# A change to a kernel

A Trainium2 kernel in raw Bass. Each change is traced through the code before it is run; then its result is given, and at the end why.

## The inputs

The reference program's inputs, by name, type and shape:

~~~text
x: float32 [32, 112, 256]
ctx_1024: float32 [32, 375, 256]
L0_attn_Wq: float32 [256, 256]
L0_attn_bq: float32 [256]
L0_attn_Wk: float32 [256, 256]
L0_attn_bk: float32 [256]
L0_attn_Wv: float32 [256, 256]
L0_attn_bv: float32 [256]
L0_attn_Wo: float32 [256, 256]
L0_attn_bo: float32 [256]
L0_xattn_Wq: float32 [256, 256]
L0_xattn_bq: float32 [256]
L0_xattn_Wk: float32 [256, 256]
L0_xattn_bk: float32 [256]
L0_xattn_Wv: float32 [256, 256]
L0_xattn_bv: float32 [256]
L0_xattn_Wo: float32 [256, 256]
L0_xattn_bo: float32 [256]
L0_ffn_w_gate: float32 [768, 256]
L0_ffn_w_up: float32 [768, 256]
L0_ffn_w_down: float32 [256, 768]
~~~

## The kernel

This version passes the check below. Parts that the changes do not touch are left out, as marked.

~~~python
from contextlib import ExitStack
import numpy as np
import concourse.bass as bass
from concourse import mybir
F32 = mybir.dt.float32
F32R = mybir.dt.float32r
BF16 = mybir.dt.bfloat16
I16 = mybir.dt.int16
U16 = mybir.dt.uint16
ALU = mybir.AluOpType
ACT = mybir.ActivationFunctionType
AX = mybir.AxisListType
B, L, S, D = 32, 112, 375, 256
H, HD = 16, 16
P = 128
KT = D // P
OCT, QUAD = 8, 4
# ... lines 18 to 23 left out
NSH = len(SHIFTED)
NBH = len(BY_HEAD)
QW = QUAD * L
HALF_ROWS = QUAD * HD
BANK = 512
SCALE = HD ** -0.5
EPS = 1e-5
F = 768
FT = F // P
GT = 4 * L
NG = B * L // GT
QBLK = 32
QMAX = 2.0 ** 15 - 1.0
WMAX = 2.0 ** 3 - 1.0
TINY = 1e-12
# ... lines 39 to 55 left out
WORK_OF = {use: bank for bank, uses in enumerate(WORK_USES) for use, _ in uses}
SLOT_OF = {unit: slot for slot, uses in enumerate(SLOT_USES) for unit, _ in uses}
# ... lines 58 to 65 left out
class Batch:
    def __init__(self, pair, off):
        self.pair, self.off = pair, off
        self.par = off % 2
        self.looped = not isinstance(pair, int)
# ... lines 71 to 88 left out
        return sum(1 for _ in before(WORK_USES[WORK_OF[use]], use, self.off))
    def fills(self, use):
# ... lines 91 to 100 left out
def wait(eng, sem, value):
    if isinstance(value, int) and value <= 0:
        return
    eng.wait_ge(sem, value)
def decoder(nc, a, out, x2_dram):
    with ExitStack() as persist:
        def keep(name, shape, dt=F32):
            return persist.enter_context(nc.sbuf_tensor(name, shape, dt))
        ident = keep("ident", [P, P])
        x2T_all = keep("x2T_all", [P, KT, B * L])
        xmax_all = keep("xmax_all", [P, B])
        wT = {n: [keep(f"{n}T_{p}", [P, KT, F], F32R) for p in ("hi", "lo")] for n in ("w_up", "w_gate")}
# ... lines 113 to 120 stand in the diff
        def sb(name, shape, dt=F32):
            return ctx.enter_context(nc.sbuf_tensor(name, shape, dt))
        self.a = a
        self.const_ld = ctx.enter_context(nc.semaphore("const_ld"))
        self.cleared = ctx.enter_context(nc.semaphore("alibi_cleared"))
        names = ("aWq", "aWk", "aWv", "aWo", "xWq", "xWk", "xWv", "xWo")
        early = {"xWk": 0, "xWv": KT * D}
        w = {n: sb(n, [P, KT, D]) for n in names if n not in early}
        for n, at in early.items():
            w[n] = x2T_all[:, 0, at:at + KT * D].rearrange("p (k n) -> p k n", k=KT)
        split = {n: [sb(f"{n}_{p}", [P, KT, D], F32R) for p in ("hi", "lo")] for n in ("xWk", "xWv")}
        bcol = {n: sb(n, [P, KT]) for n in ("abq", "abk", "abv", "xbq", "xbk")}
        brow = {n: sb(n, [P, D]) for n in ("abo", "xbv", "xbo")}
        mask8 = sb("mask8", [P, OCT])
        mask4 = sb("mask4", [P, QUAD])
        even_odd = sb("even_odd", [P, 2])
        sel_raw = x2T_all[:, 1, 0:QW]
        sel = sb("sel", [P, QW], F32R)
        alibi_l = sb("alibi_l", [P, L], BF16)
        alibi_r = sb("alibi_r", [P, KT, QW], BF16)
        columns = {"abq": "a_bq", "abk": "a_bk", "abv": "a_bv", "xbq": "x_bq", "xbk": "x_bk"}
        rows = {"abo": "a_bo", "xbv": "x_bv", "xbo": "x_bo"}
        N_CONST = len(names) + len(columns) + len(rows) + 8
        self.w, self.split, self.bcol, self.brow, self.early = w, split, bcol, brow, early
        self.mask8, self.mask4, self.even_odd, self.sel_raw, self.sel = mask8, mask4, even_odd, sel_raw, sel
        self.alibi_l, self.alibi_r = alibi_l, alibi_r
        self.names, self.columns, self.rows = names, columns, rows
        self.LOADED = 16 * N_CONST
    def load_weights(self, eng, names):
        for n in names:
            eng.dma_start(self.w[n] if n in self.early else self.w[n][:],
                          self.a[n].rearrange("(k p) n -> p k n", p=P)).then_inc(self.const_ld, 16)
    def load_columns(self, eng):
        for n, src in self.columns.items():
            eng.dma_start(self.bcol[n][:], self.a[src].rearrange("(m p) -> p m", p=P),
                          allow_slow_non_contiguous=True).then_inc(self.const_ld, 16)
    def load_rows(self, eng):
        for n, src in self.rows.items():
            eng.dma_start(self.brow[n][:], self.a[src].rearrange("(o n) -> o n", o=1).broadcast_to([P, D]))\
                .then_inc(self.const_ld, 16)
        for dst, src in ((self.mask8, "mask8"), (self.even_odd, "even_odd")):
            eng.dma_start(dst[:], self.a[src]).then_inc(self.const_ld, 16)
        for q in range(2):
            eng.dma_start(self.sel_raw[HALF_ROWS * q:HALF_ROWS * (q + 1)], self.a["sel"][0:HALF_ROWS, 0:QW])\
                .then_inc(self.const_ld, 16)
    def clear_alibi(self, pool):
        pool.memset(self.alibi_l[:], 0.0).then_inc(self.cleared, 1)
        pool.memset(self.alibi_r[:], 0.0).then_inc(self.cleared, 1)
    def load_alibi(self, eng):
        eng.wait_ge(self.cleared, 2)
        terms = self.a["alibi_r"].rearrange("r (t q n) -> r t q n", t=KT, q=2)
        for q in range(2):
# ... lines 173 to 263 stand in the diff
        def sem(name):
            return ctx.enter_context(nc.semaphore(name))
        w, split, bcol, brow = constants.w, constants.split, constants.bcol, constants.brow
        mask8, mask4, even_odd, sel_raw, sel = constants.mask8, constants.mask4, constants.even_odd, constants.sel_raw, constants.sel
        alibi_l, alibi_r, const_ld = constants.alibi_l, constants.alibi_r, constants.const_ld
        half = sb("half", [P, 1])
        warm = sb("warm", [P, 2])
        x_in = [sb(f"x_in{p}", [L, D]) for p in range(2)]
        ctx_in = [sb(f"ctx_in{p}", [C, NC, D]) for p in range(2)]
        ctxT = [sb(f"ctxT_{p}", [P, KT, SP], F32R) for p in ("hi", "lo")]
        KxT = [[sb(f"KxT{q}_{p}", [P, KT, S], F32R) for p in ("hi", "lo")] for q in range(2)]
        Vx = [sb(f"Vx{p}", [C, NC, D]) for p in range(2)]
# ... lines 276 to 312 left out
        score = [ctx.enter_context(nc.psum_tensor(f"score{p}", [P, 2, BANK], F32)) for p in range(2)]
# ... lines 314 to 336 left out
        x_dram, ctx_dram = a["x"], a["ctx"]
        def iterations(eng, step):
            for i in range(FIRST, LOOP_FROM):
                step(*stages(0, i))
            with eng.Fori(0, LOOP_PAIRS) as r:
                step(*stages(r, LOOP_FROM))
# ... lines 343 to 348 stand in the diff
                bank = WORK_OF[use]
                if n.exists() and (bank not in latest or n.first_fills(use) > latest[bank][0].first_fills(latest[bank][1])):
                    latest[bank] = (n, use)
            return latest.items()
        def wait_fill(eng, *uses):
            for bank, (n, use) in latest_of_banks(uses):
                eng.wait_ge(filled[bank], n.fills(use) + 1)
        def wait_drain(eng, *uses):
            for bank, (n, use) in latest_of_banks(uses):
                eng.wait_ge(drained[bank], n.fills(use) + 1)
        block = ctx.enter_context(nc.Block())
        @block.sync
        def _(sp):
            def load_x(n):
                wait(sp, xb_done, n.back(2).times(1, 1))
                sp.dma_start(x_in[n.par][:], x_dram[bass.ds(n.times(1), 1)].rearrange("o l d -> (o l) d"))\
                    .then_inc(x_ld[n.par], 16)
            def load_ctx(n):
                wait_fill(sp, (n.back(2), "ctxT1"))
                sp.dma_start(ctx_in[n.par][:],
                             ctx_dram[bass.ds(n.times(1), 1)].rearrange("o (c s) d -> s (o c) d", c=NC))\
                    .then_inc(ctx_ld[n.par], 16)
            def save_x2(n):
                sp.wait_ge(x2_done, n.times(1, 1))
                sp.dma_start(x2_dram[bass.ds(n.times(1), 1)].rearrange("o l d -> (o l) d"), x2[:])\
                    .then_inc(x2_saved, 16)
            def step(n0, n1, n2, n3, n4, n5, n6):
                if n3:
# ... lines 377 to 388 stand in the diff
                pool.memset(ctxT[h][:, :, S:SP].bitcast(F32), 0.0).then_inc(consts, 1)
            pool.memset(xmax_all[:], 0.0).then_inc(consts, 1)
            pool.wait_ge(const_ld, constants.LOADED)
# ... lines 392 to 394 left out
            def block_diagonal(dst, src, t, done):
                for h in range(2):
                    ins = pool.tensor_tensor(
                        dst[h][:, t],
                        src[h][:, t:t + 1, :].bitcast(F32).broadcast_to([P, QUAD, L]),
                        mask4[:].rearrange("p (h o) -> p h o", o=1).broadcast_to([P, QUAD, L]), ALU.mult)
                ins.then_inc(done, 1)
            def diagonal_keys(n, t):
                if t == 0:
                    wait_drain(pool, (n, "Ks"))
                wait(pool, scores_s, n.back(1).times(KT, t + 1))
                block_diagonal(Kbd, Ks, t, kbd_done)
            def diagonal_queries(n, t):
                if t == 0:
                    wait_drain(pool, (n, "Qx"))
                wait(pool, scores_c, n.back(1).times(NU, NC * (t + 1)))
# ... lines 411 to 422 left out
            def step(n0, n1, n2, n3, n4, n5, n6):
# ... lines 424 to 435 left out
                    add_output_bias(n5)
                if n4:
                    inverse_root(n4, 0)
# ... lines 439 to 444 stand in the diff
                act.activation(split[n][0][:], w[n], ACT.Copy).then_inc(consts, 1)
            act.activation(sel[:], sel_raw, ACT.Copy).then_inc(consts, 1)
            def exp_self(n, t):
                act.wait_ge(nmax_s_done, n.times(KT, t + 1))
                wait_fill(act, (n.back(1), f"PT{2 * t + 1}"))
                wait(act, rz_s, n.back(1).times(KT, t + 1))
                slot = SLOT_OF[f"S{t}"]
                for h in range(OCT):
                    g = OCT * t + h
                    ins = act.activation(Ps[:, g, :], score[slot][0:L, h // QUAD, (h % QUAD) * L:(h % QUAD + 1) * L],
                                         ACT.Exp, bias=nmax_s[:, g:g + 1], accum_out=Zs[:, g:g + 1])
                ins.then_inc(exp_s, 1)
            def exp_by_head(n, u):
                i = BY_HEAD.index(u)
                act.wait_ge(nmax_h_done, n.times(NBH, i + 1))
                wait(act, av_done, n.times(NU, u - 1))
# ... lines 461 to 466 left out
            def exp_shifted(n, u):
                act.wait_ge(shifted, n.shifts(SHIFTED.index(u) + 1))
                wait(act, av_done, n.times(NU, u - 1))
                act.activation(Px[u % 2][:].rearrange("s (q h) l -> s q (h l)", q=2),
                               score[SLOT_OF[f"C{u}"]][0:C, :, 0:QW], ACT.Exp).then_inc(exp_c, 1)
            def copy_max(n, u):
                i = SHIFTED.index(u)
                act.wait_ge(nmaxT_done, n.shifts(i + 1))
                wait(act, shifted, n.shifts(i - 1))
                act.activation(nmaxT[(n.par * NSH + i) % 2][:, 0:C], maxT[:, 0:C], ACT.Copy).then_inc(nmaxT_copied, 1)
# ... lines 477 to 482 left out
            def hi_queries_self(n):
                wait(act, scores_s, n.back(1).times(KT, KT))
                hi_with_bias(n, "Qs", Qs[0], bcol["abq"], qs_hi)
            def hi_keys_self(n):
                wait(act, kbd_done, n.back(1).times(KT, KT))
                hi_with_bias(n, "Ks", Ks[0], bcol["abk"], ks_hi)
            def hi_queries_cross(n):
                wait(act, qbd_done, n.back(1).times(KT, KT))
                hi_with_bias(n, "Qx", Qx[0], bcol["xbq"], qx_hi)
            def drain_copy(n, use, dst, rows_, cols, readers):
                b = WORK_OF[use]
                wait_fill(act, (n, use), *((n.back(1), r) for r in readers))
                act.activation(dst, work[b][0:rows_, 0:cols], ACT.Copy).then_inc(drained[b], 1)
# ... lines 496 to 505 left out
            def copy_values_self(n):
                drain_copy(n, "Vs", Vs[:], L, D, ("AVs1",))
            def copy_probs(n, j):
                drain_copy(n, f"PT{j}", PsT[:, QUAD * j:QUAD * (j + 1), :].rearrange("k h q -> k (h q)"), L, QW,
                           (f"AVs{j // 2}",))
            def even_self(n, t):
                use = f"AVs{t}"
                wait_fill(act, (n, use))
                wait(act, sum_s, n.back(1).times(KT, t + 1))
                act.activation(evenT[:, t, :], work[WORK_OF[use]][:, 0:L], ACT.Copy,
                               scale=even_odd[:, 0:1]).then_inc(even_s, 1)
            def even_cross(n):
                act.wait_ge(av_done, n.times(NU, NU))
                wait(act, oxT_done, n.back(1).times(1, 1))
                act.activation(evenX[:], outX[:, :, 0:L], ACT.Copy, scale=even_odd[:, 0:1]).then_inc(even_x, 1)
            def hi_context(n, k):
# ... lines 522 to 524 left out
                act.activation(ctxT[0][:, k, 0:S], work[WORK_OF[use]][:, 0:S], ACT.Copy).then_inc(ctx_hi, 1)
            def hi_keys_cross(n, m):
                use = f"K{m}"
                wait_fill(act, (n, use))
                wait(act, scores_c, n.back(2).times(NU, NC * (m + 1)))
                act.activation(KxT[n.par][0][:, m, :], work[WORK_OF[use]][:, 0:S], ACT.Identity,
                               bias=bcol["xbk"][:, m:m + 1]).then_inc(kx_hi, 1)
            def step(n0, n1, n2, n3, n4, n5, n6):
# ... lines 533 to 552 left out
                    hi_queries_self(n5)
                if n3:
                    hi_queries_cross(n3)
                if n4:
                    exp_self(n4, 1)
                if n3:
                    hi_keys_cross(n3, 1)
                if n2:
                    copy_max(n2, 5)
                if n4:
                    hi_context(n4, 0)
                if n2:
                    exp_shifted(n2, 5)
                if n4:
                    copy_probs(n4, 2)
                    copy_probs(n4, 3)
                    even_self(n4, 0)
                if n3:
# ... lines 571 to 576 stand in the diff
                    even_cross(n2)
                if n1:
                    copy_x2T(n1)
                if n4:
                    even_self(n4, 1)
                if n3:
                    exp_by_head(n3, 1)
                if n4:
# ... lines 585 to 590 stand in the diff
        @block.vector
        def _(dve):
            dve.wait_ge(const_ld, constants.LOADED)
            for n in ("aWq", "xWq"):
                dve.tensor_scalar(w[n][:], w[n][:], SCALE, None, ALU.mult).then_inc(consts, 1)
            for n in ("abq", "xbq"):
                dve.tensor_scalar(bcol[n][:], bcol[n][:], SCALE, None, ALU.mult).then_inc(consts, 1)
            dve.wait_ge(consts, 13)
            for n in ("xWk", "xWv"):
                dve.tensor_tensor(split[n][1][:], w[n], split[n][0][:].bitcast(F32), ALU.subtract)\
                    .then_inc(consts, 1)
            dve.tensor_copy(x1T[:], bcol["abv"][:].rearrange("p (k o) -> p k o", o=1).broadcast_to([P, KT, L]))\
                .then_inc(bv_spread, 1)
            dve.wait_ge(bv_product, 1)
            dve.tensor_tensor(brow["abo"][0:L, :], work[0][0:L, 0:D], brow["abo"][0:L, :], ALU.add)\
                .then_inc(bo_folded, 1)
            def sum_cross(n, u):
                p = u % 2
                dve.wait_ge(exp_c, n.times(NU, u + 1))
                dve.tensor_reduce(Zc[p][:], Px[p][:], AX.X, ALU.add).then_inc(z_c, 1)
            def reciprocal_cross(n, u):
                if u in BY_HEAD:
                    dve.wait_ge(exp_c, n.times(NU, u + 1))
                else:
                    dve.wait_ge(z_c, n.shifts(SHIFTED.index(u) + 1))
                dve.reciprocal(rZc[u % 2][:], Zc[u % 2][:]).then_inc(rz_c, 1)
# ... lines 617 to 625 left out
            def max_cross(n, u):
                dve.wait_ge(scores_c, n.times(NU, u + 1))
                if u in BY_HEAD:
                    i = BY_HEAD.index(u)
                    wait(dve, exp_c, n.exps(i - 2))
                    dst, done = nmax_h[(n.par * NBH + i) % 2][:].rearrange("s (q h) -> s q h", q=2), nmax_h_done
                else:
                    i = SHIFTED.index(u)
                    wait(dve, nmaxT_done, n.shifts(i - 1))
                    dst, done = of_halves(nmax_c[(n.par * NSH + i) % 2]), nmax_c_done
                dve.tensor_reduce(dst,
                                  score[SLOT_OF[f"C{u}"]][0:C, :, 0:QW].rearrange("s q (h l) -> s q h l", h=QUAD),
                                  AX.X, ALU.max, negate=True).then_inc(done, 1)
            def max_self(n, t):
                dve.wait_ge(scores_s, n.times(KT, t + 1))
                wait(dve, exp_s, n.back(1).times(KT, t + 1))
                dve.tensor_reduce(nmax_s[:, OCT * t:OCT * (t + 1)].rearrange("s (q h) -> s q h", q=2),
                                  score[SLOT_OF[f"S{t}"]][0:L, :, 0:QW].rearrange("s q (h l) -> s q h l", h=QUAD),
                                  AX.X, ALU.max, negate=True).then_inc(nmax_s_done, 1)
            def lo_with_bias(n, use, dst, hi, bias, hi_sem):
# ... lines 646 to 651 left out
            def lo_context(n, k):
                b = WORK_OF[f"ctxT{k}"]
                dve.wait_ge(ctx_hi, n.times(KT, k + 1))
                dve.tensor_tensor(ctxT[1][:, k, 0:S], work[b][:, 0:S], ctxT[0][:, k, 0:S].bitcast(F32),
                                  ALU.subtract).then_inc(drained[b], 1)
# ... lines 657 to 668 left out
            def reciprocal_self(n, t):
                dve.wait_ge(exp_s, n.times(KT, t + 1))
                h = slice(OCT * t, OCT * (t + 1))
                dve.reciprocal(rZs[:, h], Zs[:, h]).then_inc(rz_s, 1)
# ... lines 673 to 678 left out
            def pick_self(n, t):
                dve.wait_ge(even_s, n.times(KT, t + 1))
                dve.scalar_tensor_tensor(sumT[:, t, :], work[WORK_OF[f"AVs{t}"]][:, L:2 * L], even_odd[:, 1:2],
                                         evenT[:, t, :], ALU.mult, ALU.add).then_inc(sum_s, 1)
# ... lines 683 to 688 left out
            def pick_cross(n):
                dve.wait_ge(even_x, n.times(1, 1))
                wait_fill(dve, (n.back(1), "Ox"))
                dve.scalar_tensor_tensor(OxT[:], outX[:, :, L:2 * L], even_odd[:, 1:2], evenX[:],
                                         ALU.mult, ALU.add).then_inc(oxT_done, 1)
            def residual(n, k):
# ... lines 695 to 698 left out
                dve.tensor_tensor(sum_[:], work[b][0:L, 0:D], add[:], ALU.add).then_inc(drained[b], 1)
# ... lines 700 to 709 left out
            def norm_self(n):
                dve.wait_ge(rstd_done[0], n.times(1, 1))
                wait_fill(dve, (n.back(1), "x1T"))
                wait(dve, x1b_done, n.back(1).times(1, 1))
                dve.tensor_scalar(x1[:], r1[:], mv[0][:, 0:1], rstd[0][:, 0:1], ALU.subtract, ALU.mult)\
                    .then_inc(x1_done, 1)
            def norm_cross(n):
                dve.wait_ge(rstd_done[1], n.times(1, 1))
                wait_fill(dve, (n.back(1), "x2T"))
                wait(dve, x2_saved, n.times(16))
                wait(dve, xmax_done, n.times(1))
                dve.tensor_scalar(x2[:], r2[:], mv[1][:, 0:1], rstd[1][:, 0:1], ALU.subtract, ALU.mult)\
                    .then_inc(x2_done, 1)
            def largest(n):
                dve.wait_ge(x2_done, n.times(1, 1))
                dve.tensor_reduce(xmax_all[0:L, bass.ds(n.times(1), 1)], x2[:], AX.X, ALU.max,
                                  apply_absolute_value=True).then_inc(xmax_done, 1)
            def step(n0, n1, n2, n3, n4, n5, n6):
# ... lines 728 to 749 left out
                    normalise_values(n2, 5)
                if n4:
                    divide_self(n4, 0)
                    lo_context(n4, 1)
# ... lines 754 to 759 stand in the diff
                    reciprocal_cross(n3, 0)
                if n4:
                    divide_self(n4, 1)
                if n2:
                    pick_cross(n2)
                if n3:
# ... lines 766 to 771 stand in the diff
                if n3:
                    max_cross(n3, 2)
                if n2:
                    residual(n2, 1)
# ... lines 776 to 788 left out
                    mean_variance(n4, 0)
                    values_with_bias(n4, 1)
                    add_eps(n4, 0)
                if n3:
# ... lines 793 to 798 stand in the diff
                    normalise_values(n3, 2)
                    max_cross(n3, 4)
                    sum_cross(n3, 3)
                if n6:
                    lo_with_bias(n6, "Ks", Ks[1], Ks[0], bcol["abk"], ks_hi)
                if n3:
                    reciprocal_cross(n3, 3)
                if n2:
# ... lines 807 to 829 stand in the diff
                ins = pe.matmul(work[0][0:L, 0:D], x1T[:, k, :], w["aWo"][:, k, :], start=(k == 0), stop=(k == KT - 1))
            ins.then_inc(bv_product, 1)
            pe.wait_ge(bo_folded, 1)
            def fill(n, use, *sources):
                bank = WORK_OF[use]
                wait_drain(pe, *((n, s) for s in sources if WORK_OF[s] != bank))
                wait(pe, drained[bank], n.fills(use))
                return work[bank]
            def wait_slot(n, unit):
                last, batch = next(before(SLOT_USES[SLOT_OF[unit]], unit, n.off), (None, None))
                if last is not None:
                    old = Batch(n.pair, batch)
                    kind, u = last[0], int(last[1:])
                    wait(pe, *((exp_s, old.times(KT, u + 1)) if kind == "S" else (exp_c, old.times(NU, u + 1))))
            def three(dst, lhs, rhs, first, last):
                pe.matmul(dst, lhs[0], rhs[0], start=first, stop=False)
                pe.matmul(dst, lhs[0], rhs[1], start=False, stop=False)
                return pe.matmul(dst, lhs[1], rhs[0], start=False, stop=last)
            def row_halves(dst, lhs, rhs, t, cols, first):
                for i, (a, b) in enumerate(((0, 0), (0, 1), (1, 0))):
                    for q in range(2):
                        rows = slice(HALF_ROWS * q, HALF_ROWS * (q + 1))
# ... lines 852 to 888 left out
            def self_scores(n, t):
# ... lines 890 to 892 left out
                dst = score[SLOT_OF[f"S{t}"]][0:L]
                for q in range(2):
                    rows = slice(HALF_ROWS * q, HALF_ROWS * (q + 1))
                    pe.matmul(dst[:, q, 0:QW], alibi_l[rows], alibi_r[rows, t], start=True, stop=False)
                row_halves(dst, Qs, Kbd, t, slice(0, L), False).then_inc(scores_s, 1)
# ... lines 898 to 905 left out
            def transpose_max(n, u):
                i = SHIFTED.index(u)
                pe.wait_ge(nmax_c_done, n.shifts(i + 1))
                wait(pe, nmaxT_copied, n.shifts(i))
                pe.transpose(maxT[:, 0:C], nmax_c[(n.par * NSH + i) % 2][:], ident[0:C, 0:C]).then_inc(nmaxT_done, 1)
            def shift(n, u):
                i = SHIFTED.index(u)
                pe.wait_ge(nmaxT_copied, n.shifts(i + 1))
                for q in range(2):
                    rows = slice(HALF_ROWS * q, HALF_ROWS * (q + 1))
# ... lines 916 to 918 left out
            def cross_values(n, u):
                t, c = divmod(u, NC)
                pe.wait_ge(vn_done, n.times(NU, u + 1))
                if u == 0:
                    wait(pe, oxT_done, n.times(1))
# ... lines 924 to 950 left out
            def transpose_probs(n, j):
# ... lines 952 to 954 left out
                for h in range(QUAD):
                    ins = pe.transpose(b[0:L, h * L:(h + 1) * L], Ps[:, QUAD * j + h, :], ident[0:L, 0:L])
                ins.then_inc(filled[WORK_OF[use]], 1)
            def self_values(n, t):
# ... lines 959 to 961 left out
                pe.transpose(b[:, 2 * L:3 * L], rZrep[:, t].rearrange("q h e -> q (h e)"), ident[0:L, 0:L])
# ... lines 963 to 967 left out
            def step(n0, n1, n2, n3, n4, n5, n6):
                if n1:
                    transpose_x2(n1)
                if n4:
# ... lines 972 to 977 stand in the diff
                if n3:
                    cross_values(n3, 0)
                    cross_scores(n3, 2)
# ... lines 981 to 1004 left out
                if n6:
                    project_T(n6, "Ks", w["aWk"], xT, "xT")
# ... lines 1007 to 1012 left out
                if n6:
                    project_T(n6, "Qs", w["aWq"], xT, "xT")
                if n4:
                    project_T(n4, "Qx", w["xWq"], x1T, "x1T")
                if n3:
                    cross_values(n3, 3)
                    cross_scores(n3, 5)
# ... lines 1020 to 1025 stand in the diff
                    transpose_max(n3, 5)
                if n4:
                    cross_scores(n4, 0)
                if n3:
# ... lines 1030 to 1045 left out
def feed_forward(nc, out, x2_dram, ident, x2T_all, xmax_all, wT, w_down):
    with ExitStack() as keep:
        def sb(name, shape, dt=F32):
            return keep.enter_context(nc.sbuf_tensor(name, shape, dt))
# ... lines 1050 to 1061 left out
class GlobalMax:
    def __init__(self, ctx, nc, name, ones, ident, bank):
        self.ones, self.ident, self.bank = ones, ident, bank
        self.diag = ctx.enter_context(nc.sbuf_tensor(f"{name}_diag", [P, P], F32))
        self.col = ctx.enter_context(nc.sbuf_tensor(f"{name}_col", [P, 1], F32))
        self.top = ctx.enter_context(nc.sbuf_tensor(f"{name}_top", [P, 1], F32))
        self.col_done = ctx.enter_context(nc.semaphore(f"{name}_col_done"))
        self.diag_done = ctx.enter_context(nc.semaphore(f"{name}_diag_done"))
        self.spread = ctx.enter_context(nc.semaphore(f"{name}_spread"))
        self.top_done = ctx.enter_context(nc.semaphore(f"{name}_top_done"))
# ... lines 1072 to 1074 left out
    def spread_out(self, dve, maxima):
        dve.tensor_reduce(self.col[:], maxima, AX.X, ALU.max).then_inc(self.col_done, 1)
        dve.wait_ge(self.col_done, 1)
        dve.tensor_scalar(self.diag[:], self.ident[:], self.col[:, 0:1], None, ALU.mult).then_inc(self.diag_done, 1)
    def gather(self, dve):
        dve.wait_ge(self.spread, 1)
        dve.tensor_reduce(self.top[:], self.bank, AX.X, ALU.max).then_inc(self.top_done, 1)
        dve.wait_ge(self.top_done, 1)
    def tensor(self, pe):
        pe.wait_ge(self.diag_done, 1)
        pe.matmul(self.bank, self.ones[:], self.diag[:], start=True, stop=True).then_inc(self.spread, 1)
HG = FT // 2
# ... lines 1087 to 1099 left out
class Steps:
    def __init__(self, dve, sem):
        self.dve, self.sem, self.count = dve, sem, 0
# ... lines 1103 to 1111 left out
def gate_and_up(nc, x2T_all, xmax_all, w_gate, w_up, w_down, wd, ident, ones, U, up_q, xh, tiny):
    GATE, UP, HIDDEN = 0, 1, 2
    N = HG * GT
    N_FILLS = 2 * KT
    with ExitStack() as ctx:
        def sb(name, shape, dt=F32):
            return ctx.enter_context(nc.sbuf_tensor(name, shape, dt))
        def sem(name):
            return ctx.enter_context(nc.semaphore(name))
# ... lines 1121 to 1129 left out
        bank = [ctx.enter_context(nc.psum_tensor(f"gbank{h}", [P, HG, BANK], F32)) for h in range(2)]
# ... lines 1131 to 1134 left out
        turned, hi_done, lo_done = sem("d_turned"), sem("d_hi_done"), sem("d_lo_done")
# ... lines 1136 to 1143 left out
        block = ctx.enter_context(nc.Block())
# ... lines 1145 to 1149 left out
        def _(pool):
            pool.memset(ones[:], 1.0).then_inc(ones_done, 1)
            def up_parts(g, p):
                pool.wait_ge(product, g * 2 + (NH - 2))
                pool.tensor_copy(xh[p][0][:], xpart(x2T_all, g, 0))
                pool.tensor_copy(xh[p][1][:], xpart(x2T_all, g, 1)).then_inc(up_parts_done, 1)
            def up_step(g, p, last):
                if not last:
                    up_parts(g + 1, 1 - p)
            over_groups(pool, up_step)
        @block.scalar
        def _(act):
            def parts(stage, g, p):
                wait(act, product, g * 2 + (stage * NH - 2))
                act.activation(xh[p][0][:], xpart(x2T_all, g, 0), ACT.Copy)
                act.activation(xh[p][1][:], xpart(x2T_all, g, 1), ACT.Copy).then_inc(x_parts, 1)
            def store_gate(g, h):
                act.wait_ge(product, g * 2 + (h + 1))
                act.activation(half_of(U, g, h), bank[h][:, :, 0:GT], ACT.Copy).then_inc(gate_stored, 1)
# ... lines 1169 to 1176 left out
            def down_high(f):
                act.wait_ge(turned, f + 1)
                act.activation(down_part(0, f), turned_rows(f), ACT.Copy).then_inc(hi_done, 1)
            def sigmoid(g, h):
                wait(act, glu_done, g * 2 + (h - 1))
# ... lines 1182 to 1184 left out
                act.activation(sig[h], gate_q[h], ACT.Sigmoid, scale=tiny["gate_scale"][:, 0:1]).then_inc(sig_done, 1)
# ... lines 1186 to 1203 left out
            def hidden_step(g, p, last):
                first = isinstance(g, int) and g == 0
# ... lines 1206 to 1226 left out
        def _(dve):
# ... lines 1228 to 1234 left out
            def largest_of_U(n, stored, maxed, g, h):
                dve.wait_ge(stored, g * 2 + (h + 1))
                dve.tensor_reduce(maxima[n][:, bass.ds(g * 2 + h, 1)], half_of(U, g, h), AX.XY, ALU.max,
                                  apply_absolute_value=True).then_inc(maxed, 1)
# ... lines 1239 to 1250 left out
            def largest_up(g, h):
                dve.wait_ge(product, g * 2 + (UP * NH + h + 1))
                dve.tensor_reduce(maxima["up"][:, bass.ds(g * 2 + h, 1)], bank[h][:, :, 0:GT], AX.XY, ALU.max,
                                  apply_absolute_value=True).then_inc(up_maxed, 1)
# ... lines 1255 to 1326 left out
        def _(pe):
            def products(stage, w, g, p, h, freed, freed_before):
# ... lines 1329 to 1337 left out
                for m in range(h * HG, (h + 1) * HG):
                    for k in range(KT):
                        lhs = [x[:, k, m * P:(m + 1) * P] for x in w]
                        rhs = [x[:, k, :] for x in xh[p]]
                        dst = bank[h][:, m % HG, 0:GT]
# ... lines 1343 to 1380 left out
def down(nc, out, x2_dram, x2T_all, w_up, wd, U, up_q, tiny):
    TG = GT // L
    PAIR = 2 * L
    with ExitStack() as ctx:
        def sb(name, shape, dt=F32):
            return ctx.enter_context(nc.sbuf_tensor(name, shape, dt))
        def sem(name):
            return ctx.enter_context(nc.semaphore(name))
# ... lines 1389 to 1392 left out
        integers = up_q[:].rearrange("p g m t -> p (g m t)")
# ... lines 1394 to 1404 left out
        obank = [ctx.enter_context(nc.psum_tensor(f"obank{p}", [P, BANK], F32)) for p in range(4)]
# ... lines 1406 to 1411 left out
        block = ctx.enter_context(nc.Block())
        @block.sync
        def _(sp):
            def load(n, par):
                sp.dma_start(x2[par], x2_dram[bass.ds(n, 1)].rearrange("o l d -> (o l) d")).then_inc(x2_ld[par], 16)
            def store(n, par, count):
                sp.wait_ge(res_done, count)
                sp.dma_start(out[bass.ds(n, 1)].rearrange("o l d -> (o l) d"), res[par]).then_inc(out_st[par], 16)
            for t in range(TG):
                load(t, t)
            with sp.Fori(0, NG - 1) as g:
                for t in range(TG):
                    sp.wait_ge(resid_done, g * TG + (t + 1))
                    load(g * TG + (t + TG), t)
                    store(g * TG + t, t % 2, g * TG + (t + 1))
            for t in range(TG):
                store(B - TG + t, t % 2, B - TG + t + 1)
            for p in range(2):
                sp.wait_ge(out_st[p], 16 * (B // 2))
        @block.gpsimd
        def _(pool):
            pool.memset(half[:], -0.5).then_inc(half_done, 1)
            pool.wait_ge(half_done, 1)
            def root(count, p):
                pool.wait_ge(fvar_done, count)
                pool.tensor_tensor(rstd[p][:], vare[p][:], half[:], ALU.pow).then_inc(frstd_done, 1)
            with pool.Fori(0, NG) as g:
                for t in range(TG):
                    root(g * TG + (t + 1), t % 2)
        @block.scalar
        def _(act):
            def ints(g, q):
                wait(act, split_done, g * 2 + (q - 1))
                act.activation(hq[q], U[:, bass.ds(g, 1), :, q * PAIR:(q + 1) * PAIR].rearrange("p o m t -> p (o m) t"),
                               ACT.Copy, scale=tiny["h_inv"][:, 0:1]).then_inc(ints_done, 1)
            def floats(g, q):
                act.wait_ge(split_done, g * 2 + (q + 1))
                wait(act, down_done, g * TG + (2 * q - 2))
                act.activation(hh[q][0], hq_high[q], ACT.Copy)
                act.activation(hh[q][1], hq_low[q], ACT.Copy).then_inc(floats_done, 1)
            ints(0, 0)
            ints(0, 1)
            floats(0, 0)
            ints(1, 0)
            floats(0, 1)
            ints(1, 1)
            floats(1, 0)
            with act.Fori(1, NG - 1) as g:
                ints(g + 1, 0)
                floats(g, 1)
                ints(g + 1, 1)
                floats(g + 1, 0)
            floats(NG - 1, 1)
        @block.vector
        def _(dve):
# ... lines 1467 to 1510 left out
        def _(pe):
            def tile(g, t):
                q = t // 2
                if t % 2 == 0:
                    pe.wait_ge(floats_done, g * 2 + (q + 1))
                wait(pe, resid_done, g * TG + (t - (TG - 1)))
                for m in range(FT):
                    lhs, rhs = [x[:, m, t % 2 * L:(t % 2 + 1) * L] for x in hh[q]], [x[:, m, :] for x in wd]
                    dst = obank[t][0:L, 0:D]
                    pe.matmul(dst, lhs[0], rhs[0], start=(m == 0), stop=False)
                    pe.matmul(dst, lhs[0], rhs[1], start=False, stop=False)
                    ins = pe.matmul(dst, lhs[1], rhs[0], start=False, stop=(m == FT - 1))
                ins.then_inc(down_done, 1)
            for t in range(TG):
                tile(0, t)
            with pe.Fori(1, NG) as g:
                for t in range(TG):
                    tile(g, t)
# ... lines 1529 to 1534 left out
def shape_constants():
# ... lines 1536 to 1538 left out
        for _ in range(3):
# ... lines 1540 to 1542 left out
    row = np.arange(P)
# ... lines 1544 to 1555 left out
def kernel(**inputs):
# ... lines 1557 to 1566 left out
    x2_dram = nc.dram_tensor("x2_scratch", (B, L, D), F32, kind="Internal").ap()
# ... lines 1568 to 1570 left out
~~~

## The check

Each version is built for the chip and then run in the instruction-level simulator with its race detector on. The run must end, and the outputs must be finite and agree with the reference within bounds. A version can fail by a data race, a semaphore race, a deadlock, NaN or inf, wrong values, a read of memory that it has not written, or a refusal by the build. The simulator fills memory that was never written with NaN and refuses most reads of bytes that still belong to an earlier tile.

## Change 1, to the kernel above

~~~diff
--- before.py
+++ after.py
@@ -113,8 +113,8 @@
         w_down = keep("w_down", [P, KT, F])
         with ExitStack() as scope:
             constants = AttentionConstants(scope, nc, a, x2T_all)
-            quantise_weights(nc, a, ident, wT, w_down, constants)
-            attention(nc, a, ident, x2T_all, xmax_all, x2_dram, constants)
+            weights = WeightQuantiser(scope, nc, a, ident, x2T_all, wT, w_down)
+            attention(nc, a, ident, x2T_all, xmax_all, x2_dram, constants, weights)
         feed_forward(nc, out, x2_dram, ident, x2T_all, xmax_all, wT, w_down)
 class AttentionConstants:
     def __init__(self, ctx, nc, a, x2T_all):
@@ -173,91 +173,78 @@
             rows = slice(HALF_ROWS * q, HALF_ROWS * q + 6)
             eng.dma_start(self.alibi_l[rows], self.a["alibi_l"]).then_inc(self.const_ld, 16)
             eng.dma_start(self.alibi_r[rows], terms[:, :, q]).then_inc(self.const_ld, 16)
-def quantise_weights(nc, a, ident, wT, w_down, constants):
+class WeightQuantiser:
+    ORDER = ("w_up", "w_gate", "w_down")
     NB = KT * F // QBLK
-    with ExitStack() as ctx:
-        def sb(name, shape, dt=F32):
-            return ctx.enter_context(nc.sbuf_tensor(name, shape, dt))
-        def sem(name):
-            return ctx.enter_context(nc.semaphore(name))
-        order = ("w_up", "w_gate", "w_down")
-        load_order = ("w_up", "w_down", "w_gate")
-        raw = {n: sb(f"raw_{n}", [P, NB, QBLK]) for n in order}
-        quant = {n: sb(f"quant_{n}", [P, NB, QBLK], I16) for n in order}
-        value = {n: sb(f"value_{n}", [P, NB, QBLK]) for n in order[:2]}
-        scale = {n: sb(f"scale_{n}", [P, NB]) for n in order}
-        inverse = {n: sb(f"inverse_{n}", [P, NB]) for n in order}
-        bank = [ctx.enter_context(nc.psum_tensor(f"wbank{p}", [P, BANK], F32)) for p in range(2)]
-        HALF = F // 2
-        N_FILLS = 2 * KT
-        loaded = {n: sem(f"loaded_{n}") for n in order}
-        ident_ld, step_done, value_done = sem("ident_ld"), sem("step_done"), sem("value_done")
-        turned, hi_done, lo_done = sem("turned"), sem("hi_done"), sem("lo_done")
-        block = ctx.enter_context(nc.Block())
-        @block.sync
-        def _(sp):
-            for n in load_order:
-                sp.dma_start(raw[n][:].rearrange("p (t b) e -> p t (b e)", t=a[n].shape[0] // P),
-                             a[n].rearrange("(t p) i -> p t i", p=P)).then_inc(loaded[n], 16)
-            sp.dma_start(ident[:], a["ident"]).then_inc(ident_ld, 16)
-            constants.load_weights(sp, constants.names)
-        @block.vector
-        def _(dve):
-            def lo_half(f):
-                n, k, h = order[f // N_FILLS], (f // 2) % KT, f % 2
-                cols = slice(h * HALF, (h + 1) * HALF)
-                dve.wait_ge(hi_done, f + 1)
-                dve.tensor_tensor(wT[n][1][:, k, cols], bank[f % 2][:, 0:HALF], wT[n][0][:, k, cols].bitcast(F32),
-                                  ALU.subtract).then_inc(lo_done, 1)
-            for e, n in enumerate(load_order):
-                dve.wait_ge(loaded[n], 16)
-                dve.tensor_reduce(scale[n][:], raw[n][:], AX.X, ALU.max, apply_absolute_value=True)\
-                    .then_inc(step_done, 1)
-                dve.wait_ge(step_done, 4 * e + 1)
-                dve.tensor_scalar(scale[n][:], scale[n][:], 1.0 / WMAX, TINY, ALU.mult, ALU.max).then_inc(step_done, 1)
-                dve.wait_ge(step_done, 4 * e + 2)
-                dve.reciprocal(inverse[n][:], scale[n][:]).then_inc(step_done, 1)
-                dve.wait_ge(step_done, 4 * e + 3)
-                dve.tensor_tensor(quant[n][:], raw[n][:],
-                                  inverse[n][:].rearrange("p (b o) -> p b o", o=1).broadcast_to([P, NB, QBLK]),
-                                  ALU.mult).then_inc(step_done, 1)
-                dve.wait_ge(step_done, 4 * e + 4)
-                dst = value[n][:] if n in value else w_down[:].rearrange("p t (b e) -> p (t b) e", e=QBLK)
-                dve.tensor_tensor(dst, quant[n][:],
-                                  scale[n][:].rearrange("p (b o) -> p b o", o=1).broadcast_to([P, NB, QBLK]),
-                                  ALU.mult).then_inc(value_done, 1)
-                if n == "w_down":
-                    for f in range(N_FILLS):
-                        lo_half(f)
-            for f in range(N_FILLS, 2 * N_FILLS):
-                lo_half(f)
-        @block.gpsimd
-        def _(pool):
-            constants.clear_alibi(pool)
-        @block.scalar
-        def _(act):
-            constants.load_columns(act)
-            constants.load_rows(act)
-            constants.load_alibi(act)
-            for f in range(2 * N_FILLS):
-                n, k, h = order[f // N_FILLS], (f // 2) % KT, f % 2
-                act.wait_ge(turned, f + 1)
-                act.activation(wT[n][0][:, k, h * HALF:(h + 1) * HALF], bank[f % 2][:, 0:HALF], ACT.Copy)\
-                    .then_inc(hi_done, 1)
-        @block.tensor
-        def _(pe):
-            pe.wait_ge(ident_ld, 16)
-            for f in range(2 * N_FILLS):
-                e, k, h = f // N_FILLS, (f // 2) % KT, f % 2
-                pe.wait_ge(value_done, (1, 3)[e])
-                if f >= 2:
-                    pe.wait_ge(lo_done, f - 1)
-                rows = value[order[e]][:].rearrange("p (t b) e -> p t (b e)", t=FT)
-                for j in range(FT // 2):
-                    ins = pe.transpose(bank[f % 2][:, j * P:(j + 1) * P],
-                                       rows[:, h * (FT // 2) + j, k * P:(k + 1) * P], ident[:])
-                ins.then_inc(turned, 1)
-def attention(nc, a, ident, x2T_all, xmax_all, x2_dram, constants):
+    HALF = F // 2
+    N_FILLS = 2 * KT
+    def __init__(self, ctx, nc, a, ident, x2T_all, wT, w_down):
+        self.a, self.ident, self.wT, self.w_down = a, ident, wT, w_down
+        n = KT * F
+        def blocks(ap):
+            return ap.rearrange("p (b e) -> p b e", e=QBLK)
+        def integers(row, at):
+            return blocks(x2T_all[:, row, at:at + n // 2].bitcast(I16))
+        self.raw = {"w_gate": blocks(x2T_all[:, 0, 2 * KT * D:2 * KT * D + n]),
+                    "w_up": blocks(x2T_all[:, 1, QW:QW + n]),
+                    "w_down": w_down[:].rearrange("p t (b e) -> p (t b) e", e=QBLK)}
+        self.quant = {"w_gate": integers(0, 2 * KT * D + n), "w_up": integers(1, QW + n),
+                      "w_down": integers(1, QW + n + n // 2)}
+        self.scale = {n: ctx.enter_context(nc.sbuf_tensor(f"scale_{n}", [P, self.NB], F32)) for n in self.ORDER}
+        self.inverse = {n: ctx.enter_context(nc.sbuf_tensor(f"inverse_{n}", [P, self.NB], F32)) for n in self.ORDER}
+        self.loaded = {n: ctx.enter_context(nc.semaphore(f"loaded_{n}")) for n in self.ORDER}
+        self.ident_ld, self.step_done, self.value_done, self.turned, self.hi_done, self.lo_done = (
+            ctx.enter_context(nc.semaphore(n))
+            for n in ("ident_ld", "w_step_done", "w_value_done", "w_turned", "w_hi_done", "w_lo_done"))
+    def load_ident(self, sp):
+        sp.dma_start(self.ident[:], self.a["ident"]).then_inc(self.ident_ld, 16)
+    def load(self, sp):
+        for n in self.ORDER:
+            sp.dma_start(self.raw[n].rearrange("p (t b) e -> p t (b e)", t=self.a[n].shape[0] // P),
+                         self.a[n].rearrange("(t p) i -> p t i", p=P)).then_inc(self.loaded[n], 16)
+    def spread(self, ap):
+        return ap[:].rearrange("p (b o) -> p b o", o=1).broadcast_to([P, self.NB, QBLK])
+    def scales(self, dve, n):
+        e = self.ORDER.index(n)
+        dve.wait_ge(self.loaded[n], 16)
+        dve.tensor_reduce(self.scale[n][:], self.raw[n], AX.X, ALU.max, apply_absolute_value=True)\
+            .then_inc(self.step_done, 1)
+        dve.wait_ge(self.step_done, 4 * e + 1)
+        dve.tensor_scalar(self.scale[n][:], self.scale[n][:], 1.0 / WMAX, TINY, ALU.mult, ALU.max)\
+            .then_inc(self.step_done, 1)
+        dve.wait_ge(self.step_done, 4 * e + 2)
+        dve.reciprocal(self.inverse[n][:], self.scale[n][:]).then_inc(self.step_done, 1)
+    def integers(self, dve, n):
+        e = self.ORDER.index(n)
+        dve.wait_ge(self.step_done, 4 * e + 3)
+        dve.tensor_tensor(self.quant[n], self.raw[n], self.spread(self.inverse[n]), ALU.mult).then_inc(self.step_done, 1)
+    def values(self, dve, n):
+        e = self.ORDER.index(n)
+        dve.wait_ge(self.step_done, 4 * e + 4)
+        dve.tensor_tensor(self.raw[n], self.quant[n], self.spread(self.scale[n]), ALU.mult).then_inc(self.value_done, 1)
+    def part(self, p, f):
+        n, k, h = self.ORDER[f // self.N_FILLS], (f // 2) % KT, f % 2
+        return self.wT[n][p][:, k, h * self.HALF:(h + 1) * self.HALF]
+    def turn(self, pe, banks, fills):
+        for f in fills:
+            e, k, h = f // self.N_FILLS, (f // 2) % KT, f % 2
+            pe.wait_ge(self.value_done, e + 1)
+            wait(pe, self.lo_done, f - 1)
+            rows = self.raw[self.ORDER[e]].rearrange("p (t b) e -> p t (b e)", t=FT)
+            for j in range(FT // 2):
+                ins = pe.transpose(banks[f % 2][:, j * P:(j + 1) * P],
+                                   rows[:, h * (FT // 2) + j, k * P:(k + 1) * P], self.ident[:])
+            ins.then_inc(self.turned, 1)
+    def high(self, act, banks, fills):
+        for f in fills:
+            act.wait_ge(self.turned, f + 1)
+            act.activation(self.part(0, f), banks[f % 2][:, 0:self.HALF], ACT.Copy).then_inc(self.hi_done, 1)
+    def low(self, dve, banks, fills):
+        for f in fills:
+            dve.wait_ge(self.hi_done, f + 1)
+            dve.tensor_tensor(self.part(1, f), banks[f % 2][:, 0:self.HALF], self.part(0, f).bitcast(F32),
+                              ALU.subtract).then_inc(self.lo_done, 1)
+def attention(nc, a, ident, x2T_all, xmax_all, x2_dram, constants, weights):
     with ExitStack() as ctx:
         def sb(name, shape, dt=F32):
             return ctx.enter_context(nc.sbuf_tensor(name, shape, dt))
@@ -343,6 +330,10 @@
                 step(*stages(r, LOOP_FROM + 1))
             for i in range(LOOP_TO, B):
                 step(*stages(0, i))
+        turn_banks = [score[0][:, q, :] for q in range(2)]
+        UP_FILLS, GATE_FILLS = range(weights.N_FILLS), range(weights.N_FILLS, 2 * weights.N_FILLS)
+        def first(n):
+            return n is not None and not n.looped and n.off == 0
         def latest_of_banks(uses):
             latest = {}
             for n, use in uses:
@@ -377,12 +368,17 @@
                     load_ctx(n3)
                 if n6:
                     load_x(n6)
+                if first(n5):
+                    weights.load(sp)
                 if n0:
                     save_x2(n0)
+            weights.load_ident(sp)
+            constants.load_weights(sp, constants.names)
             iterations(sp, step)
             sp.wait_ge(x2_saved, 16 * B)
         @block.gpsimd
         def _(pool):
+            constants.clear_alibi(pool)
             pool.memset(half[:], -0.5).then_inc(consts, 1)
             for h in range(2):
                 pool.memset(nmax_c[h][:], 0.0).then_inc(consts, 1)
@@ -439,6 +435,9 @@
             iterations(pool, step)
         @block.scalar
         def _(act):
+            constants.load_columns(act)
+            constants.load_rows(act)
+            constants.load_alibi(act)
             act.wait_ge(const_ld, constants.LOADED)
             act.activation(warm[:, 0:1], mask8[:, 0:1], ACT.Exp)
             for n in ("xWk", "xWv"):
@@ -571,6 +570,8 @@
                     copy_max(n3, 0)
                 if n4:
                     hi_context(n4, 1)
+                if first(n4):
+                    weights.high(act, turn_banks, UP_FILLS)
                 if n3:
                     exp_shifted(n3, 0)
                 if n2:
@@ -585,6 +586,8 @@
                     hi_keys_cross(n4, 0)
                 if n5:
                     exp_self(n5, 0)
+                if first(n4):
+                    weights.high(act, turn_banks, GATE_FILLS)
                 if n3:
                     copy_max(n3, 2)
             iterations(act, step)
@@ -754,6 +757,8 @@
                 if n3:
                     max_cross(n3, 1)
                     sum_cross(n3, 0)
+                if first(n4):
+                    weights.low(dve, turn_banks, UP_FILLS)
                 if n4:
                     pick_self(n4, 1)
                 if n3:
@@ -766,6 +771,9 @@
                     normalise_values(n3, 0)
                 if n5:
                     max_self(n5, 0)
+                if first(n5):
+                    weights.values(dve, "w_up")
+                    weights.scales(dve, "w_gate")
                 if n4:
                     residual(n4, 0)
                     lo_keys_cross(n4, 0)
@@ -793,6 +801,8 @@
                     max_cross(n3, 3)
                 if n4:
                     norm_self(n4)
+                if first(n4):
+                    weights.scales(dve, "w_down")
                 if n3:
                     sum_cross(n3, 2)
                     reciprocal_cross(n3, 2)
@@ -807,23 +817,36 @@
                     mean_variance(n2, 1)
                 if n3:
                     normalise_values(n3, 3)
+                if first(n5):
+                    weights.integers(dve, "w_gate")
                 if n5:
                     spread_reciprocal(n5, 0)
                     max_self(n5, 1)
+                if first(n5):
+                    weights.values(dve, "w_gate")
                 if n2:
                     add_eps(n2, 1)
                 if n6:
                     lo_with_bias(n6, "Qs", Qs[1], Qs[0], bcol["abq"], qs_hi)
+                if first(n6):
+                    weights.scales(dve, "w_up")
+                    weights.integers(dve, "w_up")
                 if n4:
                     lo_with_bias(n4, "Qx", Qx[1], Qx[0], bcol["xbq"], qx_hi)
                 if n3:
                     reciprocal_cross(n3, 4)
                     max_cross(n3, 5)
+                if first(n4):
+                    weights.integers(dve, "w_down")
                 if n4:
                     values_with_bias(n4, 2)
+                if first(n4):
+                    weights.values(dve, "w_down")
+                    weights.low(dve, turn_banks, GATE_FILLS)
             iterations(dve, step)
         @block.tensor
         def _(pe):
+            pe.wait_ge(weights.ident_ld, 16)
             pe.wait_ge(consts, 15)
             pe.wait_ge(bv_spread, 1)
             for k in range(KT):
@@ -972,6 +995,8 @@
                     self_values(n4, 1)
                 if n5:
                     self_scores(n5, 0)
+                if first(n4):
+                    weights.turn(pe, turn_banks, UP_FILLS)
                 if n4:
                     keys_cross(n4, 0)
                     project_out_self(n4)
@@ -1020,6 +1045,8 @@
                 if n4:
                     values_cross(n4, 2)
                     keys_cross(n4, 1)
+                if first(n4):
+                    weights.turn(pe, turn_banks, GATE_FILLS)
                 if n5:
                     transpose_ctx(n5, 0)
                 if n3:
~~~

### Trace

1. Hunks, in order.
   - `decoder`: `quantise_weights` becomes a `WeightQuantiser` object handed to `attention`.
   - The class puts `raw` and `quant` inside `x2T_all` and `w_down`. It adds six `[P, 48]` tiles and the semaphores `loaded_*`, `ident_ld`, `w_step_done`, `w_value_done`, `w_turned`, `w_hi_done`, `w_lo_done`.
   - `attention` helpers: `turn_banks` are the two banks of `score[0]`. `UP_FILLS` is 0..3, `GATE_FILLS` is 4..7, and `first(n)` selects batch 0 outside the loop.
   - SP: ident and constant loads go before the steps, `weights.load` at `first(n5)`. Pool: `clear_alibi`. ACT: the constant loads.
   - ACT step: `high` UP after `hi_context(n4, 1)`, `high` GATE after `exp_self(n5, 0)`.
   - DVE step: `scales`, `integers`, `values` and `low` at several points; `low` GATE is the last entry.
   - PE: an `ident_ld` wait, `turn` UP after `self_scores(n5, 0)`, `turn` GATE after `keys_cross(n4, 1)`.

2. Does the new storage overlap anything live? n = 2·768 = 1536 words; a row of `x2T_all` has 32·112 = 3584. Row 0: early weights 0..1023, raw gate 1024..2559, quant gate 2560..3327. Row 1: `sel_raw` 0..447, raw up 448..1983, quant up 1984..2751, quant down 2752..3519. All fit and are disjoint. Batch 0's `copy_x2T(n1)` comes three steps after `first(n4)`. `value` now overwrites `raw` in place; `values` waits for `step_done` 4e+4, so `integers` has finished reading `raw`.

3. Are the DVE counters consistent with the new order? At `first(n6)`, up takes `step_done` to 4. At `first(n5)`, `values("w_up")` waits for 4, gate runs 5..8, and `value_done` reaches 2. At `first(n4)`, down runs 9..12. The order is up, gate, down, matching `e` = 0, 1, 2. `turn` waits for `value_done` 1 for fills 0..3 and 2 for 4..7. These agree.

4. DVE asks for `loaded["w_up"]` at `first(n6)`, but SP issues that load one step later, at `first(n5)`. Does SP get there? The intervening `load_x` for batches 0 and 1 waits on `xb_done` for an earlier batch, which does not exist, so `wait` returns at once. SP reaches `weights.load` without DVE.

5. The blocks removed with the old function also removed a barrier. `const_ld` still totals 16·(8+5+3+8), and ACT, Pool and DVE wait for `constants.LOADED`. `load_alibi` waits for `cleared` 2, and Pool clears first. PE's use of `ident` is covered by `pe.wait_ge(weights.ident_ld, 16)`. The SBUF growth is 6·192 = 1152 bytes; the total cannot be formed from the printed lines.

6. UP trip, step s with n4 = batch 0, n5 = batch 1, n6 = batch 2. PE turns 0 and 1 freely, then fill 2 runs `wait(pe, self.lo_done, f - 1)` = 1. ACT reaches `high` UP after `hi_context(n4, 1)`. DVE reaches `low` UP early in its step, after `lo_context(n4, 1)`, which needs that same `hi_context`. ACT does it before `high`, so the printed lines let the three engines alternate through fill 3 and leave `lo_done` = 4.

7. GATE trip, same step. Fill 4 waits for `lo_done` 3 and fill 5 for 4; both hold. Fill 6 waits for 5, and only `low` of fill 4 supplies that. On DVE `low` GATE is the last entry of step s, so everything DVE does earlier in that step must complete without ACT passing `high` GATE. Does it?

8. Earlier in DVE's step s stands `lo_with_bias(n6, "Qs", Qs[1], Qs[0], bcol["abq"], qs_hi)`, for batch 2. It takes the high part `Qs[0]` and the semaphore `qs_hi`. Its body is left out, but the low part cannot be formed before the high part exists, and `qs_hi` is passed for that wait. The high part is made by `hi_with_bias(n, "Qs", Qs[0], bcol["abq"], qs_hi)`, called on ACT as `hi_queries_self(n5)`. Batch 2 is n6 in step s and n5 in step s+1. So DVE's step s needs an ACT instruction of step s+1.

9. Is that skew real rather than a misreading? A second pair shows it: DVE runs `lo_with_bias(n4, "Qx", …, qx_hi)` in step s, while ACT runs `hi_queries_cross(n3)`, one step later for the same batch. A third does too: ACT ends its step with `copy_max(n3, 2)`, so the shifted exponential of unit 2 falls in its next step, while DVE has `sum_cross(n3, 2)` within its current one. In the earlier kernel ACT simply went on into step s+1.

10. ACT in step s now meets `weights.high(act, turn_banks, GATE_FILLS)` just before `copy_max(n3, 2)`. It does fills 4 and 5, then waits at `act.wait_ge(self.turned, 7)`. PE's fill 6 waits for `lo_done` 5. DVE's `low` for fill 4 stands behind `lo_with_bias(n6, "Qs")`, which waits for ACT's `hi_queries_self` in step s+1. The Trainium skill's PSUM page describes the ScalarE and VectorE queues as strict FIFO, so neither can pass its blocked instruction. The cycle is ACT → PE → DVE → ACT, with nothing outside it to raise `lo_done`.

11. Could two banks absorb it? GATE has four fills and there are two banks; only fills 4 and 5 proceed without new `low` work. The cycle does not depend on timing.

12. Remaining question: are the last reads of `score[0]` ordered before the next score written there? `wait_slot` tests only `exp_s` and `exp_c`, not `lo_done`. `SLOT_USES` and the tail of the PE step are left out, so this stays open. It would matter after fill 7, which is never reached.

13. Weighing: storage, counters, loads and UP fills hold on the printed lines. The GATE fills close a wait cycle across ACT, PE and DVE in the step where batch 0 is n4, on every schedule. A race on `score[0]` is only possible and lies later. The forecast is a hang.

Verdict before the run: it deadlocks (chance of passing: 6 in 100).

### Result

The version deadlocked.

~~~text
DeadlockException: Deadlock detected!
simulate(): machine quiescent with 11 timeline(s) still parked — deadlock:
  Core 0: PE waits for ACT, ACT waits for PE.
  The program has branches, so an instruction said to be still to come may never run.
  Core 0: PE is stuck at I-4135 (EventSemaphore, just before kernel.py:979): drained0 (Sem122) is 8 and must be >= 9. ACT I-656 (Activation, kernel.py:494) would add 1, but comes 5 instructions after I-647, where ACT is stuck; 111 more instructions would add to it.
  Core 0: ACT is stuck at I-647 (Activation, kernel.py:241): w_turned (Sem108) is 4 and must be >= 5. PE I-4195 (Matmult, kernel.py:235) would add 1, but comes 50 instructions after I-4135, where PE is stuck; 3 more instructions would add to it.
  Core 0: SP is stuck at I-73 (DMACopy, kernel.py:355): xb_done (Sem152) is 2 and must be >= 3. PL I-237 (TensorTensor, kernel.py:414) would add 1, but comes 11 instructions after I-222, where PL is stuck; 9 more instructions would add to it.
  Core 0: DVE is stuck at I-2272 (Tensor
~~~

## Trying a fix

The message shows a shorter cycle than step 10. Of the cycle's two ends, ACT stands in `high` at fill 4, where `w_turned` is 4 and needs 5. PE has not reached `turn` GATE: it is 50 instructions earlier, at a transpose that line counting puts in `transpose_probs`, with `drained0` at 8 of 9. ACT's missing `drain_copy` follows `high` GATE, likely in its next step. DVE's line is cut. Steps 8 and 9's `Qs` skew would block fill 6 as well, so moving one engine's call is not enough. The GATE trip needs a point that all three engines share. The UP trip is one: `w_turned` of 4 required `lo_done` of 2 while PE stood there. `value_done` reaches 2 a step earlier, at `first(n5)`.

~~~diff
--- before.py
+++ after.py
@@ -573,4 +573,5 @@
                 if first(n4):
                     weights.high(act, turn_banks, UP_FILLS)
+                    weights.high(act, turn_banks, GATE_FILLS)
                 if n3:
                     exp_shifted(n3, 0)
@@ -587,6 +588,4 @@
                 if n5:
                     exp_self(n5, 0)
-                if first(n4):
-                    weights.high(act, turn_banks, GATE_FILLS)
                 if n3:
                     copy_max(n3, 2)
@@ -760,4 +759,5 @@
                 if first(n4):
                     weights.low(dve, turn_banks, UP_FILLS)
+                    weights.low(dve, turn_banks, GATE_FILLS)
                 if n4:
                     pick_self(n4, 1)
@@ -843,5 +843,4 @@
                 if first(n4):
                     weights.values(dve, "w_down")
-                    weights.low(dve, turn_banks, GATE_FILLS)
             iterations(dve, step)
         @block.tensor
@@ -998,4 +997,6 @@
                 if first(n4):
                     weights.turn(pe, turn_banks, UP_FILLS)
+                    weights.turn(pe, turn_banks, GATE_FILLS)
+                    pe.wait_ge(weights.lo_done, 2 * weights.N_FILLS)
                 if n4:
                     keys_cross(n4, 0)
@@ -1046,6 +1047,4 @@
                     values_cross(n4, 2)
                     keys_cross(n4, 1)
-                if first(n4):
-                    weights.turn(pe, turn_banks, GATE_FILLS)
                 if n5:
                     transpose_ctx(n5, 0)
~~~

All eight fills now run back to back on PE, ACT and DVE, at points the run has shown they reach together. No other work stands between the fills. The added wait for `lo_done` 8 orders the last bank reads before later scores in `score[0]`, step 12's open point. Batch 0 has no n3 work in this step, so that slot is likely free. A hidden race in the reused `x2T_all` storage remains the main risk. Chance of passing: 85 in 100.

The patched version passed the check.

The run confirms that the eight fills can share one meeting point; it was not run on a chip. The hang is cured, but the overlap of the GATE fills with later work of that step is given up. Whether the wait for `lo_done` 8 is needed stays open, since `SLOT_USES` is left out and the wait was not tested alone. "Moving one engine's call is not enough" does not follow: ACT's call alone might go after `hi_queries_cross(n3)` in its next step, since DVE takes the `Qs` and the `Qx` low parts before the old place of `low` GATE. That rests on left-out lines too. The `Qs` block and the missing drain rested on left-out lines.

## Why change 1 failed

PE and ACT each run their lists in order, so a hand-off hangs if what its supplier issues first needs something behind the waiter's wait. Before the change the fills ran in a block of their own, with no attention work among them. A chip would likely hang too (not run): the Trainium skill's PSUM page gives ScalarE a strict FIFO and has matmuls run in program order.

The trace in hindsight. Step 10 found the right kind of fault: ACT blocks in the GATE `high` while another engine needs ACT's next step. The route was partly wrong.

Step 10, "It does fills 4 and 5, then waits at `act.wait_ge(self.turned, 7)`": ACT already waited at fill 4. Its cycle "ACT → PE → DVE → ACT": the message names ACT and PE alone. Step 11, "only fills 4 and 5 proceed": none did.

Step 8 rested on the left-out body of `lo_with_bias`; its cycle is not the reported one, and the patched version would clear it as well, since `low` GATE now precedes that call on DVE. Step 9's unit-2 remark holds in general, since `exp_shifted` waits for `shifted`, and `shift` for the copy that `copy_max` makes. In step s there is no `n3`, so it does not act there, and the `copy_max(n3, 2)` of step 10 is not issued.

Step 6 holds: all four UP fills were turned.

Step 12's doubt: the patched version waits for `lo_done` 8 before later scores, but its pass does not show that a race was there.

To carry over. When a cross-engine hand-off is inserted into software-pipelined steps, check that everything its supplier issues before the supplying instruction can finish without anything the waiting engine issues after its wait, including the opening of that engine's next step.
